# A change to a kernel

A Trainium2 kernel in raw Bass. Each change is traced through the code before it is run; then its result is given, and at the end why.

## The inputs

From the reference program:

~~~python
kernel_name = 'mk_adaln_d2_jaxref_r4_72da56'
~~~

The reference program's inputs, by name, type and shape:

~~~text
L0_attn_x: float32 [8, 1024, 256]
L0_attn_ln_gamma: float32 [256]
L0_attn_ln_beta: float32 [256]
L0_attn_light_qkv_w: float32 [256, 1536]
L0_attn_light_out_w: float32 [512, 256]
L0_attn_q_route_tok: float32 [256]
L0_attn_kv_route_tok: float32 [256]
L0_attn_heavy_gamma: float32 [256]
L0_attn_heavy_q_w: float32 [256, 512]
L0_attn_heavy_kv_w: float32 [8, 128, 256]
L0_attn_heavy_null_kv: float32 [2, 8, 64]
L0_attn_heavy_out_w: float32 [512, 256]
L0_attn_null_q_token: float32 [256]
L0_ffn_Win: float32 [256, 64]
L0_ffn_bin_: float32 [64]
L0_ffn_W1: float32 [64, 16]
L0_ffn_b1: float32 [64, 16]
L0_ffn_W2: float32 [64, 16]
L0_ffn_b2: float32 [64]
L0_ffn_Wout: float32 [64, 256]
L0_ffn_bout: float32 [256]
L0_c: float32 [8, 256]
L0_wmod: float32 [256, 1536]
L1_attn_Wq: float32 [256, 256]
L1_attn_Wk: float32 [256, 256]
L1_attn_Wv: float32 [256, 256]
L1_attn_q_gamma: float32 [16]
L1_attn_q_beta: float32 [16]
L1_attn_k_gamma: float32 [16]
L1_attn_k_beta: float32 [16]
L1_attn_Wo: float32 [256, 256]
L1_attn_bo: float32 [256]
L1_ffn_w1: float32 [1024, 256]
L1_ffn_b1: float32 [1024]
L1_ffn_w2: float32 [256, 1024]
L1_ffn_b2: float32 [256]
L1_c: float32 [8, 256]
L1_wmod: float32 [256, 1536]
~~~

## The kernel

This version passes the check below. Parts that the changes do not touch are left out, as marked.

~~~python
from contextlib import ExitStack
import math
import numpy as np
import concourse.bass as bass
from concourse import mybir
F32 = mybir.dt.float32
BF16 = mybir.dt.bfloat16
I32 = mybir.dt.int32
U32 = mybir.dt.uint32
ALU = mybir.AluOpType
ACT = mybir.ActivationFunctionType
AX_X = mybir.AxisListType.X
P = 128
B, N, D = 8, 1024, 256
T = N // P
KD = D // P
H0, DH = 8, 64
# ... lines 18 to 25 left out
NG = H1 // G1
# ... lines 27 to 30 left out
NH, TH = N // 2, T // 2
ZONE_B = 13648
# ... lines 33 to 37 left out
C_LNG, C_LNB, C_HG, C_BIN, C_W1, C_B1, C_W2, C_B2, C_FB1 = 0, 2, 4, 6, 7, 15, 23, 31, 32
NCOLS = 40
R_NULL, R_BOUT, R_BO, R_B2 = (i * D for i in range(4))
# ... lines 41 to 46 stand in the diff
    if dt != F32:
        v = v.bitcast(dt)
    names = " ".join(f"x{i}" for i in range(len(shape)))
    return v.rearrange(f"p ({names}) -> p {names}", **{f"x{i}": s for i, s in enumerate(shape)})
def zone(base, start):
    pos = [start]
    def view(shape, dt=F32):
        v = at(base, pos[0], shape, dt)
        pos[0] += int(np.prod(shape)) // (2 if dt == BF16 else 1)
        assert pos[0] <= ARENA
# ... lines 57 to 63 stand in the diff
PACE = {('light', 0): (1.88, 0.9), ('light', 1): (1.0, 1.1), ('att', 0): (1.79, 0.9, 0.72), ('att', 1): (1.0, 1.15, 0.72)}
FIRST = {('light', 0): (3.01, 0.54), ('light', 1): (1.2, 1.1)}
CHAIN_AHEAD = (12, 2)
# ... lines 67 to 69 left out
def steps_of(key):
    return STEPS[key[0] if key[0] in STEPS else (key[0], key[2])]
def pace_of(key, n, pace):
    if key[0] == "light":
        return (PACE if key[1] else FIRST)[key[0], key[2]][n >= (17, 12)[key[2]]]
    if key[0] == "att":
# ... lines 76 to 78 left out
def schedule():
    lanes, gate = [[], [], []], {}
    for b in range(B):
# ... lines 82 to 90 left out
        for q in range(4):
            light = ("light", b, q // 2)
# ... lines 93 to 103 left out
    def turn(lane):
        key = lanes[lane][0]
        n = done.get(key, 0)
        if n == 0 and not reached(gate.get(key, [])):
            return
        if (key[0] == "hnorm" or key[0] == "chain" and key[1] == 0 and key[2] < 2) and lag.setdefault(key, LAG) > 0:
            lag[key] -= 1
            return
        if key[0] == "chain" and key[2] == 3 and n == 41 and not reached([(("chain", key[1], 2), 42), (("att", key[1], 0), 22)]):
            return
        if key[0] == "mlp1" and key[2] == 0 and n == 1 and not reached([(("att", key[1], 0), steps_of(("att", key[1], 0)))]):
            return
        if key[0] == "light" and key[1] > 0 and key[2] == 0 and n == LOAD_STEP and not reached([(("heavy", key[1], 0), steps_of(("heavy", key[1], 0)))]):
            return
        order.append(key)
        done[key] = n + 1
        if n + 1 == steps_of(key):
            lanes[lane].pop(0)
    while any(lanes):
# ... lines 123 to 128 left out
        for lane in range(1, 3):
            if lanes[lane]:
                turn(lane)
    return order
def take(stages):
    live, left = {}, {}
    for key in ORDER:
        if key[0] not in stages:
            continue
        if key not in live:
            live[key], left[key] = stages[key[0]](key[1], key[2]), steps_of(key)
# ... lines 140 to 146 stand in the diff
        out.append(("k", m, c * NH + P, (c + 1) * NH + P))
        if c == 0:
            out.append(("k", m, 0, P))
    return out + [("v", j, 0, 0) for j in range(c, TH + 1)]
def on_act(n):
# ... lines 152 to 158 stand in the diff
def slot(c, g):
    return (NG * c + g) % 3
def group_loaded(b, c, g):
    before = sum(slot(*divmod(i, NG)) == slot(c, g) for i in range(NG * c + g + 1))
# ... lines 163 to 213 left out
def adaln_kernel(nc, a, out):
    ctx = ExitStack()
    with ctx:
# ... lines 217 to 227 left out
        ident = sb("ident", [P, P])
# ... lines 229 to 269 left out
        bank = [pb2[i // 2][:, i % 2, :] for i in range(8)]
# ... lines 271 to 304 left out
        with nc.Block() as block:
            @block.vector
            def _(v):
# ... lines 308 to 340 left out
                def modulate(u):
# ... lines 342 to 344 left out
                    v.tensor_tensor(x, x, mods[u // 4][:, u % 4, 1].unsqueeze(1).broadcast_to([P, T, D]), ALU.mult).then_inc(r_mul, 1)
# ... lines 346 to 384 left out
            def _(s):
# ... lines 386 to 390 left out
                def normalize(u, h):
                    _, _, rs, nb = r_small(u)
                    s.wait_ge(r_nb, u + 1)
                    for i in range(TH * h, TH * (h + 1)):
                        x = xs[u % XB][:, i]
                        ins = s.activation(x, x, ACT.Identity, scale=rs[:, i:i + 1], bias=nb[:, i:i + 1])
                    ins.then_inc(r_xhat, 1)
# ... lines 398 to 436 left out
            def _(t):
# ... lines 438 to 450 left out
                def turn(H):
                    u, h = divmod(H, 2)
                    t.wait_ge(r_xhat, H + 1)
                    for k in range(KD):
                        if H >= 2:
                            t.wait_ge(r_hTv if k else r_hTa, H - 1)
                        for i in range(TH):
                            mm = t.transpose(bank[2 * h + k][:, i * P:(i + 1) * P], xs[u % XB][:, TH * h + i, k * P:(k + 1) * P], ident[:, :])
                        mm.then_inc(r_turn, 1)
# ... lines 460 to 583 left out
        for _ in range(NITER):
# ... lines 585 to 627 left out
        with nc.Block() as block:
# ... lines 629 to 866 left out
            def _(s):
                s.preload_act_table_set("natural_log_exp_and_others")
                for it in range(1, NITER):
                    s.wait_ge(c_to_act, it)
                    s.activation(cex, cu, ACT.Exp, scale=1.0 / temper[it], bias=cm, accum_out=part).then_inc(sum_ready, 1)
                    s.wait_ge(sum_all, it)
                    s.activation(lns, bank[3][:, 0:1], ACT.Ln).then_inc(c_act, 1)
                    for n, (m, c0, nn) in enumerate(TURNS):
                        if TURN_STEP[n] + 1 == it:
# ... lines 876 to 878 left out
                            s.activation(dst, bank[6 + n % 2][:, 0:nn * P].rearrange("p (c q) -> p c q", q=P), ACT.Copy).then_inc(b_take, 1)
                s.wait_ge(c_to_act, NITER)
                s.activation(cex, cw, ACT.Exp, scale=-1.0).then_inc(c_act, 1)
            @block.tensor
            def _(t):
# ... lines 884 to 888 left out
                t.transpose(bank[1][0:1, 0:P], pmax, ident[:, :]).then_inc(c_pe, 1)
                take_vec()
                t.matmul(bank[2][:, 0:1], row, ident[0:1, 0:1], start=True, stop=True).then_inc(c_pe, 1)
# ... lines 892 to 914 left out
                t.transpose(bank[1][:, 0:P], cu, ident[:, :]).then_inc(c_pe, 1)
# ... lines 916 to 931 left out
        t_hT, a_hT, v_hT, p_zero, t_qkv, a_qkv, v_qkv, p_halo = (
            sem(n) for n in ("t_hT", "a_hT", "v_hT", "p_zero", "t_qkv", "a_qkv", "v_qkv", "p_halo"))
        t_s0, v_soft, a_exp0, v_rec0, p_norm0, t_turn0, a_pt, v_pt, t_pv0, a_on, t_o0, v_o0, p_o0 = (
            sem(n) for n in ("t_s0", "v_soft", "a_exp0", "v_rec0", "p_norm0", "t_turn0", "a_pt", "v_pt", "t_pv0", "a_on", "t_o0", "v_o0", "p_o0"))
# ... lines 936 to 944 left out
        ones_in, v_b3, t_mx, v_mx, v_nm, v_nms, t_row, v_row, t_s1, a_exp1, p_tri, t_pv1, a_og, t_og, v_rec1, v_oc, t_oc, a_oc, t_o1, v_o1, p_o1 = (
            sem(n) for n in ("ones_in", "v_b3", "t_mx", "v_mx", "v_nm", "v_nms", "t_row", "v_row", "t_s1", "a_exp1", "p_tri", "t_pv1", "a_og",
                             "t_og", "v_rec1", "v_oc", "t_oc", "a_oc", "t_o1", "v_o1", "p_o1"))
# ... lines 948 to 959 stand in the diff
        view = zone(arena, 0)
        qa = [view([G1, NH], BF16) for _ in range(3)]
        ka = [view([G1, N], BF16) for _ in range(2)] + [at(hTf, 0, [G1, N], BF16)]
        pp = [view([2, NH]) for _ in range(4)]
        ocT = view([KD, NH])
        og = [ocT[:, i] for i in range(2)]
        oc = view([TH, D])
        nm = [view([G1, TH, 3]) for _ in range(2)]
        nmf = [view([TH, G1]) for _ in range(2)]
        nms = [view([TH, 2, G1], BF16) for _ in range(2)]
        view = zone(arena, ZONE_B)
        qz = view([H0 // 2, 2, NQ])
        kh = view([H0 // 2, NQ + 1])
        vh = view([2, H0, DH])
        HB = ZONE_B + 4100
        view = zone(arena, HB)
# ... lines 976 to 979 left out
        view = zone(arena, HB)
# ... lines 981 to 985 left out
        class Lane:
            def __init__(self, j):
                z = ZONE_B + 4608 * j
                view = zone(arena, z)
                self.sT, self.rl, self.gT = view([2 * P]), [view([2 * P]) for _ in range(2)], view([2 * P])
                self.xpair = view([2, D])
                view = zone(arena, z)
# ... lines 993 to 1022 left out
        with nc.Block() as block:
            @block.tensor
            def _(t):
# ... lines 1026 to 1041 left out
                def light(b, c):
                    H = 2 * b + c
                    an = sum(QKV_A) * b + (QKV_A[0] if c else 0)
                    vn = sum(QKV_V) * b + (QKV_V[0] if c else 0)
                    for n, (kind, m, lo, hi) in enumerate(qkv_uses(c)):
                        if c == 0 and n == 0:
                            t.wait_ge(a_hT, 2 * b + 1)
# ... lines 1049 to 1054 stand in the diff
                        for w in left[bk]:
                            t.wait_ge(*w)
                        for k in range(KD):
                            if kind == "v":
                                mm = t.matmul(bank[bk], hT[:, k, (c * TH + m) * P:(c * TH + m + 1) * P], wqkv[:, k, 2 * HD:3 * HD],
                                              start=k == 0, stop=k == KD - 1)
                            else:
                                col0 = (m if kind == "q" else 4 + m) * P
                                mm = t.matmul(bank[bk][:, 0:hi - lo], wqkv[:, k, col0:col0 + P], hT[:, k, lo:hi],
# ... lines 1064 to 1111 stand in the diff
                        for j in range(4):
# ... lines 1113 to 1129 stand in the diff
                        if j % 2 == 0:
                            for w in left[bk]:
                                t.wait_ge(*w)
                        t.wait_ge(v_hrg, 4 * b + j + 1)
                        for k in range(KD):
                            mm = t.transpose(bank[bk][:, k * NQ + (j % 2) * P:k * NQ + (j % 2 + 1) * P], rg[:, j, k * P:(k + 1) * P], ident[:, :])
# ... lines 1136 to 1177 left out
                    def head_weigh(n):
                        half_, h = divmod(n, H0)
                        ob = bank[6][(h % 2) * DH:(h % 2 + 1) * DH, 3 * P:4 * P]
# ... lines 1181 to 1186 left out
                        t.matmul(ob, nullv[0:1, h, :], pth[n % 2][0:1, 2], start=False, stop=True, skip_group_check=True).then_inc(t_hpv, 1)
# ... lines 1188 to 1299 left out
                def att(b, c):
# ... lines 1301 to 1349 left out
                    def times_v(g, kt_):
# ... lines 1351 to 1354 left out
                        for h in range(G1):
# ... lines 1356 to 1362 left out
                            t.matmul(bank[3][32 * h:32 * h + HD1 + 1, q0:NH], v1[:, kt_, G1 * g + h, :], pp[pn % 4][:, h % 2, 0:w_],
                                     start=kt_ == 0, stop=kt_ >= TH * c, skip_group_check=True).then_inc(t_pv1, 1)
                        left[3] = [(a_og, (2 * b + c) * NG + g + 1)]
                    def normalize(g):
                        G = (2 * b + c) * NG + g
                        bk = max_bank()
                        for w in left[bk]:
                            t.wait_ge(*w)
                        t.wait_ge(a_og, G + 1)
                        for i in range(TH):
                            mm = t.transpose(bank[bk][:, i * P:(i + 1) * P], og[G % 2][:, i * P:(i + 1) * P], ident[:, :])
                        mm.then_inc(t_og, 1)
                        left[bk] = [(v_oc, G + 1)]
# ... lines 1376 to 1459 left out
            def _(v):
# ... lines 1461 to 1463 left out
                def turn_norm(b, c):
                    H = 2 * b + c
                    v.wait_ge(t_hT, 2 * H + 2)
                    v.tensor_scalar(hT[:, 1, WIN + c * NH:WIN + (c + 1) * NH], bank[2 * c + 1], cols[:, C_LNG + 1:C_LNG + 2], cols[:, C_LNB + 1:C_LNB + 2],
                                    ALU.mult, ALU.add).then_inc(v_hT, 1)
                def light(b, c):
                    H = 2 * b + c
                    tn = sum(QKV_T) * b + (QKV_T[0] if c else 0)
                    for n, (kind, m, lo, hi) in enumerate(qkv_uses(c)):
# ... lines 1473 to 1514 stand in the diff
                        v.wait_ge(gate01_in, 16 * (b + 1))
# ... lines 1516 to 1532 stand in the diff
                    for j in range(4):
                        v.wait_ge(g_in[j], 16 * (b + 1))
                        if j:
                            v.wait_ge(v_hss, 5 * b + j)
                        v.tensor_tensor_reduce(out=junk, in0=rg[:, j], in1=rg[:, j], scale=1.0, scalar=0.0, op0=ALU.mult, op1=ALU.add,
# ... lines 1538 to 1550 left out
                def heavy(b, _):
# ... lines 1552 to 1560 left out
                    for j in range(6):
                        yield
                        if j < 4:
# ... lines 1564 to 1572 left out
                            v.tensor_tensor(r2[:, :, hd:DH], x4[:, :, 0:hd], cs_(DH + hd, 2 * DH), ALU.mult).then_inc(v_hr2, 1)
# ... lines 1574 to 1585 left out
                    def head_invert(n):
                        sl = n % 4
# ... lines 1588 to 1590 left out
                        v.reciprocal(rch[:, sl:sl + 1], smh[:, sl:sl + 1]).then_inc(v_hrc, 1)
# ... lines 1592 to 1643 left out
                def chain(b, q):
# ... lines 1645 to 1675 left out
                    v.tensor_copy(L.gT, cols[:, C_B2:C_B2 + 1].broadcast_to([P, 2 * P])).then_inc(done, 1)
# ... lines 1677 to 1713 left out
                    def scale(i):
# ... lines 1715 to 1741 left out
                def att(b, c):
# ... lines 1743 to 1781 left out
                    def normalize(g):
                        G = (2 * b + c) * NG + g
                        ov = max_bank().rearrange("p (t h d) -> p t h d", h=G1, d=2 * HD1)
                        rc = small[:, 16 * (G % 2):16 * (G % 2) + 16].rearrange("p (t h) -> p t h", h=G1)
                        v.wait_ge(t_og, G + 1)
                        v.reciprocal(rc, ov[:, :, :, HD1]).then_inc(v_rec1, 1)
                        v.wait_ge(v_rec1, G + 1)
                        if g == 0 and G:
                            v.wait_ge(p_o1, TH * (2 * b + c))
                        v.tensor_tensor(oc[:, :, g * G1 * HD1:(g + 1) * G1 * HD1].rearrange("p t (h d) -> p t h d", d=HD1),
                                        ov[:, :, :, 0:HD1], rc.unsqueeze(3).broadcast_to([P, TH, G1, HD1]), ALU.mult).then_inc(v_oc, 1)
# ... lines 1793 to 1851 left out
            def _(s):
# ... lines 1853 to 1860 left out
                def turn_norm(b, c):
                    H = 2 * b + c
                    s.wait_ge(t_hT, 2 * H + 1)
                    s.activation(hT[:, 0, WIN + c * NH:WIN + (c + 1) * NH], bank[2 * c], ACT.Identity, scale=cols[:, C_LNG:C_LNG + 1],
                                 bias=cols[:, C_LNB:C_LNB + 1]).then_inc(a_hT, 1)
                def light(b, c):
                    H = 2 * b + c
                    tn = sum(QKV_T) * b + (QKV_T[0] if c else 0)
                    for n, (kind, m, lo, hi) in enumerate(qkv_uses(c)):
# ... lines 1870 to 1922 stand in the diff
                        s.wait_ge(split_out[1][1], 16 * SPLIT_DMAS * b)
                    for j in range(4):
                        if j % 2:
                            s.wait_ge(t_hx, 4 * b + j + 1)
                            for k in range(KD):
                                ins = s.activation(nT[:, j // 2, k], bank[6 + j // 2][:, k * NQ:(k + 1) * NQ], ACT.Copy, scale=cols[:, C_HG + k:C_HG + k + 1])
                            ins.then_inc(a_nT, 1)
                        yield
                    def turn_qk(j):
# ... lines 1932 to 1934 left out
                        if j < 2:
                            s.wait_ge(v_hset, b + 1)
                            s.activation(qz[0:DH, :, 0, q0:q0 + P], bv[0:DH], ACT.Copy)
                            s.activation(qz[DH:P, :, 1, q0:q0 + P], bv[DH:P], ACT.Copy).then_inc(a_hqkT, 1)
                        else:
                            s.activation(kh[:, :, 1 + q0:1 + q0 + P], bv, ACT.Copy).then_inc(a_hqkT, 1)
                    for j in range(6):
                        yield
                        if j < 4:
                            s.wait_ge(t_hp, 6 * b + j + 1)
                            s.wait_ge(v_hss, 5 * b + 5)
                            s.activation(hqk[:, j], bank[7], ACT.Copy, scale=DH ** -0.5 if j < 2 else 1.0).then_inc(a_hqk, 1)
# ... lines 1947 to 1949 left out
                    def head_scores(n):
                        sl = n % 4
# ... lines 1952 to 1957 left out
                        s.activation(ph[sl], bank[7][:, 0:NQ + 1], ACT.Exp, bias=mxh[:, n:n + 1], accum_out=smh[:, sl:sl + 1]).then_inc(a_hexp, 1)
                    def head_weigh(n):
                        half_, h = divmod(n, H0)
                        if h % 2:
# ... lines 1962 to 1964 left out
                            s.activation(otT[:, h // 2], bank[6][:, 3 * P:4 * P], ACT.Copy).then_inc(a_ho, 1)
# ... lines 1966 to 1972 left out
                def norm_half(b, c, banks):
# ... lines 1974 to 1977 left out
                    s.activation(hT2[:, 0], bank[banks[0]], ACT.Identity, scale=modc[:, 5 * KD, b:b + 1], bias=modc[:, 4 * KD, b:b + 1]).then_inc(a_n2, 1)
                    yield
                    yield
                def chain(b, q):
# ... lines 1982 to 1984 left out
                    def turned(op, m):
                        s.wait_ge(t_chain[j], nth(CHAIN_T, n, op + "_n2"))
                        for k in range(KD):
                            ins = s.activation(L.hT2[:, k], bank[chain_bank(c, j, op + "_n2")][:, k * D:(k + 1) * D], ACT.Identity,
                                               scale=modc[:, (m + 1) * KD + k, b:b + 1], bias=modc[:, m * KD + k, b:b + 1])
                        ins.then_inc(done, 1)
# ... lines 1991 to 1996 left out
                    s.activation(L.sT, bank[chain_bank(c, j, "win")][:, 0:2 * P], ACT.Identity, bias=cols[:, C_BIN:C_BIN + 1]).then_inc(done, 1)
                    yield
                    s.wait_ge(done, nth(CHAIN_A, n, "s"))
                    for k in range(INNER // 2):
                        if k >= 2:
                            s.wait_ge(v_chain[j], nth(CHAIN_V, n, f"g{k - 1}"))
                        s.activation(L.rl[k % 2], L.sT, ACT.Relu, scale=cols[:, C_W1 + k:C_W1 + k + 1], bias=cols[:, C_B1 + k:C_B1 + k + 1]).then_inc(done, 1)
# ... lines 2004 to 2009 left out
                    for i in range(2):
                        s.wait_ge(t_chain[j], nth(CHAIN_T, n, f"qk{i}"))
                        s.activation(L.QC[:, i], bank[chain_bank(c, j, f"qk{i}")], ACT.Copy).then_inc(done, 1)
# ... lines 2013 to 2017 left out
                    s.activation(L.hs, L.hs, ACT.Ln, scale=1.0 / HD1, bias=eps5[:, 0:1]).then_inc(done, 1)
                    yield
                    s.wait_ge(done, nth(CHAIN_A, n, "ln"))
                    s.activation(L.hs, L.hs, ACT.Exp, scale=-0.5).then_inc(done, 1)
# ... lines 2022 to 2024 left out
                    def high(i):
                        s.wait_ge(t_chain[j], nth(CHAIN_T, n, f"sp{i}"))
                        s.activation(L.parts[0][:, 2 * i:2 * i + 2], bank[chain_bank(c, j, f"sp{i}")].rearrange("p (m n) -> p m n", m=2), ACT.Copy).then_inc(done, 1)
                    def middle(i):
                        s.wait_ge(v_chain[j], nth(CHAIN_V, n, f"rr{i}"))
                        s.activation(L.parts[1][:, 2 * i:2 * i + 2], L.T1.rearrange("p t (m n) -> p (t m) n", n=2 * P)[:, 2 * i:2 * i + 2], ACT.Copy).then_inc(done, 1)
# ... lines 2031 to 2040 left out
                def att(b, c):
                    def score(g, kt_, h):
# ... lines 2043 to 2048 left out
                        s.activation(pp[pn % 4][:, h % 2, 0:w_], bank[n % 3][:, 0:w_], ACT.Exp).then_inc(a_exp1, 1)
                    def take_out(g):
                        G = (2 * b + c) * NG + g
                        s.wait_ge(t_pv1, score_no(b, c, g, TH * (c + 1) - 1, G1 - 1) + 1)
                        if G >= 2:
                            s.wait_ge(t_og, G - 1)
                        if g < 2:
                            s.wait_ge(t_o1, TH * (2 * b + c))
                        s.activation(og[G % 2], bank[3], ACT.Copy).then_inc(a_og, 1)
# ... lines 2058 to 2071 left out
                    for k in range(KD):
                        s.wait_ge(t_oc, 2 * (2 * b + c) + k + 1)
                        s.wait_ge(t_og, (2 * b + c + 1) * NG)
                        uses = NG * (len(fills(c)) + 2) + k + 1
                        s.activation(ocT[:, k], bank[MAX_BANKS[uses % 2]], ACT.Copy).then_inc(a_oc, 1)
# ... lines 2077 to 2079 left out
                def mlp1(b, c):
# ... lines 2081 to 2085 left out
                    for m in range(FT):
                        s.wait_ge(t_w1, FT * H + m + 1)
                        gelu_tables[0] = True
                        s.activation(g1[:, m], bank[banks[m % len(banks)]], ACT.Gelu,
                                     bias=cols[:, C_FB1 + m:C_FB1 + m + 1]).then_inc(a_g, 1)
# ... lines 2091 to 2094 left out
                take({"start": start, "light": light, "heavy": heavy, "chain": chain, "att": att, "mlp1": mlp1})
            @block.gpsimd
            def _(g):
                def start(b, _):
                    if b:
# ... lines 2100 to 2137 stand in the diff
                        g.wait_ge(split_out[1][0], 16 * SPLIT_DMAS * b)
                        g.wait_ge(p_chain[1], nth(CHAIN_P, 2 * b - 1, "lo1"))
                    for j in range(4):
# ... lines 2141 to 2158 left out
                def heavy(b, _):
# ... lines 2160 to 2163 left out
                    for j in range(6):
                        yield
                        if j < 4:
# ... lines 2167 to 2171 left out
                            g.tensor_tensor(r, x4, ropeg[:, j, 0:DH].unsqueeze(1).broadcast_to([P, H0, DH]), ALU.mult).then_inc(p_hrot, 1)
                        yield
                    def head_normalize(n):
                        sl = n % 4
                        g.wait_ge(v_hrc, 16 * b + n + 1)
                        g.tensor_tensor(ph[sl], ph[sl], rch[:, sl:sl + 1].broadcast_to([P, NQ + 1]), ALU.mult).then_inc(p_hn, 1)
# ... lines 2178 to 2198 left out
                def add_bias(b, c, bias, gate):
# ... lines 2200 to 2202 left out
                    g.tensor_tensor(btmp, bias, gate, ALU.mult).then_inc(p_btmp, 1)
                    g.wait_ge(p_btmp, q + 1)
                    g.tensor_tensor(x, x, btmp.unsqueeze(1).broadcast_to([P, TH, D]), ALU.add).then_inc(p_bias, 1)
                    g.wait_ge(p_bias, q + 1)
                def chain(b, q):
# ... lines 2208 to 2211 left out
                    def statistics(op, bias):
# ... lines 2213 to 2218 left out
                        g.tensor_tensor(x, x, bias.unsqueeze(1).broadcast_to([P, 2, D]), ALU.add).then_inc(done, 1)
# ... lines 2220 to 2303 left out
            def _(sp):
                def load_x(b, c):
                    sp.dma_start(xt[:, TH * c:TH * c + TH, :], a["x"][b:b + 1, c * NH:(c + 1) * NH].rearrange("o (t p) d -> p (o t) d", p=P)).then_inc(x_in[c], 16)
                def load_gates(b, lo, hi, landed):
                    sp.dma_start(gates[:, lo:hi, :], mod_d[b:b + 1, :].rearrange("o (j d) -> o j d", d=D)[:, 2 + 3 * lo:3 * hi:3, :].partition_broadcast(P)).then_inc(landed, 16)
                def load_group(b, c, g):
# ... lines 2310 to 2314 left out
                    if i >= 3:
                        sp.wait_ge(t_pv1, score_no(b, *divmod(i - 3, NG), TH * ((i - 3) // NG + 1) - 1, G1 - 1) + 1)
                    landed = slot_in[slot(c, g)]
                    sp.dma_start(qa[slot(c, g)][0:KS], split_q[heads, :, :, c * NH:(c + 1) * NH].rearrange("h d r n -> (d r) h n")).then_inc(landed, 16)
                    sp.dma_start(ka[slot(c, g)][0:KS, :, 0:(c + 1) * NH],
                                 split_k[heads, :, :, 0:(c + 1) * NH].rearrange("h d r n -> (d r) h n")).then_inc(landed, 16)
# ... lines 2321 to 2324 left out
                def begin(b, _):
# ... lines 2326 to 2338 left out
                def hrows(b, _):
# ... lines 2340 to 2348 left out
                    sp.dma_start(heavy_d.rearrange("(t p) d -> p t d", p=P), nullg.unsqueeze(1).broadcast_to([P, T, D])).then_inc(fill_in, 16)
# ... lines 2350 to 2357 left out
                def light(b, c):
# ... lines 2359 to 2499 left out
~~~

## The check

Each version is built for the chip and then run in the instruction-level simulator with its race detector on. The run must end, and the outputs must be finite and agree with the reference within bounds. A version can fail by a data race, a semaphore race, a deadlock, NaN or inf, wrong values, a read of memory that it has not written, or a refusal by the build. The simulator fills memory that was never written with NaN and refuses most reads of bytes that still belong to an earlier tile.

## Change 1, to the kernel above

~~~diff
--- before.py
+++ after.py
@@ -41,6 +41,7 @@
 R_GB = 4 * D
 NROWS = R_GB + 4 * HD1
 UNITS = TH * H0 // 2
+PAIRS = UNITS // 2
 def at(base, start, shape, dt=F32):
     n = int(np.prod(shape))
     v = base[:, start:start + (n if dt != BF16 else n // 2)]
@@ -57,7 +58,7 @@
         return v
     return view
 STEPS = {
-    "begin": 1, "start": 1, ("light", 0): 17 + 2 * (UNITS + 6), ("light", 1): 12 + 2 * (UNITS + 6),
+    "begin": 1, "start": 1, ("light", 0): 17 + 4 * (PAIRS + 3), ("light", 1): 12 + 4 * (PAIRS + 3),
     ("att", 0): 12 + 6 + 1 + 16 + 2 + 6, ("att", 1): 28 + 10 + 1 + 32 + 2 + 6,
     "hrows": 16, "heavy": 58, "chain": 42, ("mlp1", 0): 24, ("mlp1", 1): 24, "hnorm": 10,
 }
@@ -140,7 +141,10 @@
         next(live[key])
         left[key] -= 1
         if left[key] == 0:
-            assert next(live[key], None) is None, key
+            r = 0
+            while next(live[key], 1) is None:
+                r += 1
+            assert r == 0, ("OVER", key, r, [k for k in stages])
 def qkv_uses(c):
     out = [("q", m, c * NH + WIN, (c + 1) * NH + WIN) for m in range(4)]
     for m in range(4):
@@ -152,7 +156,7 @@
     return (n + 1) % 2 == 1
 def qkv_counts(c):
     uses = qkv_uses(c)
-    return (sum(k == "q" or on_act(n) for n, (k, *_) in enumerate(uses)), sum(k == "q" or not on_act(n) for n, (k, *_) in enumerate(uses)))
+    return (sum(on_act(n) for n in range(len(uses))), sum(not on_act(n) for n in range(len(uses))))
 QKV_A, QKV_V = ([qkv_counts(c)[i] for c in range(2)] for i in range(2))
 QKV_T = [len(qkv_uses(c)) for c in range(2)]
 SLOT_LOADS = [sum((NG * c + g) % 3 == s for c in range(2) for g in range(NG)) for s in range(3)]
@@ -948,12 +952,11 @@
         row_in = [sem(f"row_in{j}") for j in range(2)]
         t_w1, a_g, t_w2, v_w2, p_w2 = (sem(n) for n in ("t_w1", "a_g", "t_w2", "v_w2", "p_w2"))
         view = zone(arena, 0)
-        qt = view([H0 // 2, 2, NH])
+        qt = view([H0 // 2, NH])
         kt = view([H0 // 2, NH + 2 * WIN])
         vt = view([TH + 1, H0, DH])
-        sm = [view([2, 2 * P]) for _ in range(2)]
-        pm = [view([2, 2 * P]) for _ in range(3)]
-        pt = [view([4, P]) for _ in range(2)]
+        ps = [view([2, 2 * P]) for _ in range(6)]
+        pt = [view([4, P]) for _ in range(4)]
         onT = view([H0 // 2, P])
         xadd = view([D])
         nmx, sml, rcl = (small[:, o:o + 8] for o in (32, 40, 48))
@@ -1049,6 +1052,7 @@
                             t.wait_ge(v_hT, 2 * b + 1)
                         if c == 0 and n == 4:
                             yield from turn_norm(b, 1)
+                            t.wait_ge(p_zero, b + 1)
                             t.wait_ge(a_hT, 2 * b + 2)
                             t.wait_ge(v_hT, 2 * b + 2)
                         bk = (4, 2, 3)[n % 3]
@@ -1064,48 +1068,51 @@
                                               start=k == 0, stop=k == KD - 1)
                         mm.then_inc(t_qkv, 1)
                         left[bk] = []
-                        if kind == "q" or on_act(n):
+                        if on_act(n):
                             an += 1
                             left[bk].append((a_qkv, an))
-                        if kind == "q" or not on_act(n):
+                        else:
                             vn += 1
                             left[bk].append((v_qkv, vn))
                         yield
                     t.wait_ge(a_qkv, an)
                     t.wait_ge(v_qkv, vn)
-                    t.wait_ge(p_zero, 2 * (b + 1))
                     if c == 1:
                         t.wait_ge(p_halo, 2 * (b + 1))
-                    def scores(n):
-                        i, p_ = divmod(n, H0 // 2)
-                        bk = n % 2
-                        for w in left[bk]:
-                            t.wait_ge(*w)
+                    def scores(m):
                         for j in range(2):
-                            mm = t.matmul(bank[bk][:, j * 2 * P:(j + 1) * 2 * P], qt[:, p_, j, i * P:(i + 1) * P], kt[:, p_, i * P:i * P + 2 * P],
-                                          start=True, stop=True)
+                            for w in left[j]:
+                                t.wait_ge(*w)
+                        for n in (2 * m, 2 * m + 1):
+                            i, p_ = divmod(n, H0 // 2)
+                            for j in range(2):
+                                mm = t.matmul(bank[j][:, (n % 2) * 2 * P:(n % 2 + 1) * 2 * P], qt[j * DH:(j + 1) * DH, p_, i * P:(i + 1) * P],
+                                              kt[j * DH:(j + 1) * DH, p_, i * P:i * P + 2 * P], start=True, stop=True)
                         mm.then_inc(t_s0, 1)
-                        left[bk] = [(v_soft, UNITS * H + n + 1)]
+                        for j in range(2):
+                            left[j] = [(v_soft, UNITS * H + 2 * m + 2)]
                     def turn(n):
+                        u = UNITS * H + n
                         for w in left[2]:
                             t.wait_ge(*w)
-                        t.wait_ge(p_norm0, UNITS * H + n + 1)
+                        t.wait_ge(p_norm0, u + 1)
                         for j in range(4):
-                            mm = t.transpose(bank[2][:, j * P:(j + 1) * P], pm[n % 3][:, j // 2, (j % 2) * P:(j % 2 + 1) * P], ident[:, :])
+                            mm = t.transpose(bank[2][:, j * P:(j + 1) * P], ps[u % 6][:, j // 2, (j % 2) * P:(j % 2 + 1) * P], ident[:, :])
                         mm.then_inc(t_turn0, 1)
-                        left[2] = [(a_pt if n % 2 else v_pt, (UNITS * H + n) // 2 + 1)]
-                    def weigh(n):
-                        i, p_ = divmod(n, H0 // 2)
-                        ob = 3 + i % 2
-                        if p_ == 0:
-                            for w in left[ob]:
-                                t.wait_ge(*w)
-                        t.wait_ge(a_pt if n % 2 else v_pt, (UNITS * H + n) // 2 + 1)
-                        for blk in range(2):
-                            for j in range(2):
-                                mm = t.matmul(bank[ob][j * DH:(j + 1) * DH, p_ * P:(p_ + 1) * P], vt[:, i + blk, 2 * p_ + j, :], pt[n % 2][:, 2 * j + blk],
-                                              start=blk == 0, stop=blk == 1, skip_group_check=True)
-                        mm.then_inc(t_pv0, 1)
+                        left[2] = [(a_pt if n % 2 else v_pt, u // 2 + 1)]
+                    def weigh(m):
+                        for n in (2 * m, 2 * m + 1):
+                            i, p_ = divmod(n, H0 // 2)
+                            ob = 3 + i % 2
+                            if p_ == 0:
+                                for w in left[ob]:
+                                    t.wait_ge(*w)
+                            t.wait_ge(a_pt if n % 2 else v_pt, (UNITS * H + n) // 2 + 1)
+                            for blk in range(2):
+                                for j in range(2):
+                                    mm = t.matmul(bank[ob][j * DH:(j + 1) * DH, p_ * P:(p_ + 1) * P], vt[:, i + blk, 2 * p_ + j, :], pt[n % 4][:, 2 * j + blk],
+                                                  start=blk == 0, stop=blk == 1, skip_group_check=True)
+                            mm.then_inc(t_pv0, 1)
                     def project(i):
                         ob = 3 + i % 2
                         t.wait_ge(a_on, TH * H + i + 1)
@@ -1113,17 +1120,27 @@
                             mm = t.matmul(bank[ob][:, 0:D], onT[:, j], wlo[:, j, :], start=j == 0, stop=j == 3)
                         mm.then_inc(t_o0, 1)
                         left[ob] = [(v_o0, TH * H + i + 1)]
-                    for n in range(UNITS + 6):
-                        if n < UNITS:
-                            scores(n)
-                        if 0 <= n - 3 < UNITS:
-                            turn(n - 3)
-                        yield
-                        if 0 <= n - 4 < UNITS:
-                            weigh(n - 4)
-                        if n >= 8 and n % 4 == 0:
-                            project(n // 4 - 2)
-                        yield
+                    for m in range(PAIRS + 2):
+                        if m >= 2:
+                            turn(2 * m - 4)
+                        yield
+                        if m < PAIRS:
+                            scores(m)
+                        if m >= 3:
+                            weigh(m - 3)
+                        yield
+                        if m >= 2:
+                            turn(2 * m - 3)
+                        yield
+                        if m >= 5 and m % 2:
+                            project((m - 5) // 2)
+                        yield
+                    weigh(PAIRS - 1)
+                    yield
+                    project(TH - 1)
+                    yield
+                    yield
+                    yield
                 def heavy(b, _):
                     for j in range(4):
                         bk = 6 + j // 2
@@ -1473,42 +1490,42 @@
                         if c == 0 and n == 4:
                             turn_norm(b, 1)
                         bk = (4, 2, 3)[n % 3]
-                        if kind == "q":
-                            v.wait_ge(t_qkv, tn + n + 1)
-                            v.wait_ge(p_zero, 2 * (b + 1))
-                            v.tensor_scalar(qt[DH:P, m, 1, :], bank[bk][DH:P], DH ** -0.5, None, ALU.mult).then_inc(v_qkv, 1)
-                        elif not on_act(n):
+                        if not on_act(n):
                             v.wait_ge(t_qkv, tn + n + 1)
                             if c == 1:
                                 v.wait_ge(p_halo, 2 * (b + 1))
-                            if kind == "k":
+                            if kind == "q":
+                                v.tensor_scalar(qt[:, m], bank[bk], DH ** -0.5, None, ALU.mult).then_inc(v_qkv, 1)
+                            elif kind == "k":
                                 v.tensor_copy(kt[:, m, lo - c * NH:hi - c * NH], bank[bk][:, 0:hi - lo]).then_inc(v_qkv, 1)
                             else:
                                 v.tensor_copy(vt[:, m, :, 0:DH], bank[bk].rearrange("p (h d) -> p h d", d=DH)).then_inc(v_qkv, 1)
                         yield
                     def soften(n):
-                        i, sl = n // (H0 // 2), n % 4
+                        i, sl, u = n // (H0 // 2), n % 4, UNITS * H + n
                         mk = wmask[:, 0 if (c, i) == (0, 0) else 2 if (c, i) == (1, TH - 1) else 1]
-                        v.wait_ge(t_s0, UNITS * H + n + 1)
-                        if H or n >= 2:
-                            v.wait_ge(a_exp0, UNITS * H + n - 1)
+                        v.wait_ge(t_s0, u // 2 + 1)
+                        if u >= 4:
+                            v.wait_ge(a_exp0, u - 3)
+                        if u >= 6:
+                            v.wait_ge(t_turn0, u - 5)
                         for j in range(2):
                             ins = v.tensor_tensor_reduce(
-                                out=sm[n % 2][:, j], in0=bank[n % 2][:, j * 2 * P:(j + 1) * 2 * P], in1=mk, scale=-1.0, scalar=3e38,
+                                out=ps[u % 6][:, j], in0=bank[j][:, (n % 2) * 2 * P:(n % 2 + 1) * 2 * P], in1=mk, scale=-1.0, scalar=3e38,
                                 op0=ALU.add, op1=ALU.min, accum_out=nmx[:, 2 * sl + j:2 * sl + j + 1])
                         ins.then_inc(v_soft, 1)
                     def turned(n):
-                        if n % 2 == 0:
-                            v.wait_ge(t_turn0, UNITS * H + n + 1)
-                            if H or n >= 2:
-                                v.wait_ge(t_pv0, UNITS * H + n - 1)
-                            v.tensor_copy(pt[n % 2].rearrange("p c q -> p (c q)"), bank[2]).then_inc(v_pt, 1)
-                    def invert(n):
-                        sl = n % 4
-                        v.wait_ge(a_exp0, UNITS * H + n + 1)
-                        if H or n >= 4:
-                            v.wait_ge(p_norm0, UNITS * H + n - 3)
-                        v.reciprocal(rcl[:, 2 * sl:2 * sl + 2], sml[:, 2 * sl:2 * sl + 2]).then_inc(v_rec0, 1)
+                        u = UNITS * H + n
+                        v.wait_ge(t_turn0, u + 1)
+                        if u >= 4:
+                            v.wait_ge(t_pv0, u - 3)
+                        v.tensor_copy(pt[n % 4].rearrange("p c q -> p (c q)"), bank[2]).then_inc(v_pt, 1)
+                    def invert(m):
+                        w = PAIRS * H + m
+                        v.wait_ge(a_exp0, 2 * w + 2)
+                        if w >= 2:
+                            v.wait_ge(p_norm0, 2 * w - 2)
+                        v.reciprocal(rcl[:, 4 * (m % 2):4 * (m % 2) + 4], sml[:, 4 * (m % 2):4 * (m % 2) + 4]).then_inc(v_rec0, 1)
                     def project(i):
                         t_ = TH * H + i
                         v.wait_ge(t_o0, t_ + 1)
@@ -1516,17 +1533,26 @@
                         if t_:
                             v.wait_ge(p_o0, t_)
                         v.tensor_tensor(xadd, bank[3 + i % 2][:, 0:D], gates[:, 0], ALU.mult).then_inc(v_o0, 1)
-                    for n in range(UNITS + 6):
-                        if n < UNITS:
-                            soften(n)
-                        if 0 <= n - 3 < UNITS:
-                            turned(n - 3)
-                        if 0 <= n - 1 < UNITS:
-                            invert(n - 1)
-                        yield
-                        if n >= 8 and n % 4 == 0:
-                            project(n // 4 - 2)
-                        yield
+                    for m in range(PAIRS + 2):
+                        if m >= 2:
+                            turned(2 * m - 4)
+                        if 1 <= m <= PAIRS:
+                            invert(m - 1)
+                        yield
+                        if m < PAIRS:
+                            soften(2 * m)
+                        yield
+                        if m < PAIRS:
+                            soften(2 * m + 1)
+                        yield
+                        if m >= 5 and m % 2:
+                            project((m - 5) // 2)
+                        yield
+                    yield
+                    project(TH - 1)
+                    yield
+                    yield
+                    yield
                 def hrows(b, _):
                     for _ in range(5):
                         yield
@@ -1870,53 +1896,56 @@
                         if c == 0 and n == 4:
                             turn_norm(b, 1)
                         bk = (4, 2, 3)[n % 3]
-                        if kind == "q":
-                            s.wait_ge(t_qkv, tn + n + 1)
-                            s.wait_ge(p_zero, 2 * (b + 1))
-                            s.activation(qt[0:DH, m, 0, :], bank[bk][0:DH], ACT.Copy, scale=DH ** -0.5).then_inc(a_qkv, 1)
-                        elif on_act(n):
+                        if on_act(n):
                             s.wait_ge(t_qkv, tn + n + 1)
                             if c == 1:
                                 s.wait_ge(p_halo, 2 * (b + 1))
-                            if kind == "k":
+                            if kind == "q":
+                                s.activation(qt[:, m], bank[bk], ACT.Copy, scale=DH ** -0.5).then_inc(a_qkv, 1)
+                            elif kind == "k":
                                 s.activation(kt[:, m, lo - c * NH:hi - c * NH], bank[bk][:, 0:hi - lo], ACT.Copy).then_inc(a_qkv, 1)
                             else:
                                 s.activation(vt[:, m, :, 0:DH], bank[bk].rearrange("p (h d) -> p h d", d=DH), ACT.Copy).then_inc(a_qkv, 1)
                         yield
                     def soften(n):
-                        sl = n % 4
-                        s.wait_ge(v_soft, UNITS * H + n + 1)
-                        if H or n >= 3:
-                            s.wait_ge(t_turn0, UNITS * H + n - 2)
-                        if H or n >= 4:
-                            s.wait_ge(v_rec0, UNITS * H + n - 3)
+                        sl, u = n % 4, UNITS * H + n
+                        s.wait_ge(v_soft, u + 1)
+                        if u >= 4:
+                            s.wait_ge(v_rec0, u // 2 - 1)
                         for j in range(2):
                             exp_tables()
-                            ins = s.activation(pm[n % 3][:, j], sm[n % 2][:, j], ACT.Exp, bias=nmx[:, 2 * sl + j:2 * sl + j + 1], scale=-1.0,
+                            ins = s.activation(ps[u % 6][:, j], ps[u % 6][:, j], ACT.Exp, bias=nmx[:, 2 * sl + j:2 * sl + j + 1], scale=-1.0,
                                                accum_out=sml[:, 2 * sl + j:2 * sl + j + 1])
                         ins.then_inc(a_exp0, 1)
                     def turned(n):
-                        if n % 2:
-                            s.wait_ge(t_turn0, UNITS * H + n + 1)
-                            if H or n >= 2:
-                                s.wait_ge(t_pv0, UNITS * H + n - 1)
-                            s.activation(pt[n % 2].rearrange("p c q -> p (c q)"), bank[2], ACT.Copy).then_inc(a_pt, 1)
-                    def weigh(n):
-                        i, p_ = divmod(n, H0 // 2)
-                        if p_ == H0 // 2 - 1:
-                            s.wait_ge(t_pv0, UNITS * H + n + 1)
-                            if H or i:
-                                s.wait_ge(t_o0, TH * H + i)
-                            s.activation(onT.rearrange("p c q -> p (c q)"), bank[3 + i % 2], ACT.Copy).then_inc(a_on, 1)
-                    for n in range(UNITS + 6):
-                        if n < UNITS:
-                            soften(n)
-                        if 0 <= n - 3 < UNITS:
-                            turned(n - 3)
-                        yield
-                        if 0 <= n - 4 < UNITS:
-                            weigh(n - 4)
-                        yield
+                        u = UNITS * H + n
+                        s.wait_ge(t_turn0, u + 1)
+                        if u >= 4:
+                            s.wait_ge(t_pv0, u - 3)
+                        s.activation(pt[n % 4].rearrange("p c q -> p (c q)"), bank[2], ACT.Copy).then_inc(a_pt, 1)
+                    def take_out(i):
+                        s.wait_ge(t_pv0, UNITS * H + (i + 1) * (H0 // 2))
+                        if H or i:
+                            s.wait_ge(t_o0, TH * H + i)
+                        s.activation(onT.rearrange("p c q -> p (c q)"), bank[3 + i % 2], ACT.Copy).then_inc(a_on, 1)
+                    for m in range(PAIRS + 2):
+                        yield
+                        if m < PAIRS:
+                            soften(2 * m)
+                        yield
+                        if m >= 2:
+                            turned(2 * m - 3)
+                        if m < PAIRS:
+                            soften(2 * m + 1)
+                        yield
+                        if m >= 4 and m % 2 == 0:
+                            take_out((m - 4) // 2)
+                        yield
+                    take_out(TH - 1)
+                    yield
+                    yield
+                    yield
+                    yield
                 def heavy(b, _):
                     if b:
                         s.wait_ge(p_w2, TH * (2 * b - 1))
@@ -2100,38 +2129,44 @@
                         g.wait_ge(t_o1, 2 * TH * b)
                     g.memset(hT[:, :, 0:WIN], 0.0)
                     g.memset(hT[:, :, WIN + N:NPAD], 0.0).then_inc(p_zero, 1)
-                    g.wait_ge(p_zero, 2 * b + 1)
-                    g.memset(qt[0:DH, :, 1], 0.0)
-                    g.memset(qt[DH:P, :, 0], 0.0).then_inc(p_zero, 1)
-                    g.wait_ge(p_zero, 2 * (b + 1))
+                    g.wait_ge(p_zero, b + 1)
                     g.wait_ge(gate2_in, 16 * (b + 1))
                     g.tensor_tensor(gbias[:, 1], rows[:, R_BO:R_BO + D], gates[:, 2], ALU.mult).then_inc(p_bias2, 1)
                     yield
                 def light(b, c):
                     H = 2 * b + c
                     if c == 1:
-                        g.wait_ge(t_s0, UNITS * H)
+                        g.wait_ge(t_s0, PAIRS * H)
                         g.tensor_copy(kt[:, :, 0:P], kt[:, :, NH:NH + P]).then_inc(p_halo, 1)
                         g.wait_ge(t_pv0, UNITS * H)
                         g.tensor_copy(vt[:, 0], vt[:, TH]).then_inc(p_halo, 1)
                     for _ in qkv_uses(c):
                         yield
                     def normalize(n):
-                        sl = n % 4
-                        g.wait_ge(v_rec0, UNITS * H + n + 1)
-                        g.tensor_tensor(pm[n % 3], pm[n % 3], rcl[:, 2 * sl:2 * sl + 2].unsqueeze(2).broadcast_to([P, 2, 2 * P]), ALU.mult).then_inc(p_norm0, 1)
+                        sl, u = n % 4, UNITS * H + n
+                        g.wait_ge(v_rec0, u // 2 + 1)
+                        g.tensor_tensor(ps[u % 6], ps[u % 6], rcl[:, 2 * sl:2 * sl + 2].unsqueeze(2).broadcast_to([P, 2, 2 * P]), ALU.mult).then_inc(p_norm0, 1)
                     def project(i):
                         g.wait_ge(v_o0, TH * H + i + 1)
                         g.wait_ge(x_in[c], 16 * (b + 1))
                         x = xt[:, TH * c + i]
                         g.tensor_tensor(x, x, xadd, ALU.add).then_inc(p_o0, 1)
-                    for n in range(UNITS + 6):
-                        if 0 <= n - 1 < UNITS:
-                            normalize(n - 1)
-                        yield
-                        if n >= 8 and n % 4 == 0:
-                            project(n // 4 - 2)
-                        yield
+                    for m in range(PAIRS + 2):
+                        if 1 <= m <= PAIRS:
+                            normalize(2 * m - 2)
+                        yield
+                        if 1 <= m <= PAIRS:
+                            normalize(2 * m - 1)
+                        yield
+                        yield
+                        if m >= 5 and m % 2:
+                            project((m - 5) // 2)
+                        yield
+                    yield
+                    project(TH - 1)
+                    yield
+                    yield
+                    yield
                 def hrows(b, _):
                     if b:
                         g.wait_ge(t_n2, 4 * b - 2)
~~~

### Trace

1. The hunks in order.
   - `PAIRS = UNITS // 2`.
   - `STEPS` for light.
   - The end check in `take`.
   - `qkv_counts`.
   - Arena views: `qt` halved, `sm`/`pm` replaced by six `ps`, `pt` doubled to four.
   - PE: `p_zero` wait moved to n == 4; q evacuated by one engine; scores per pair in banks 0/1; turn in bank 2; weigh and project in banks 3/4.
   - DVE: soften, turned, invert, project.
   - ACT: in-place exp, turned, take_out.
   - GpSimd: one `p_zero` increment per batch, `t_s0` halo count, normalize, project.

2. Step counts. TH = 4 and H0 = 8 give UNITS 16 and PAIRS 8. The old light length is 17 + 2·22 = 61; the new one is 17 + 4·11 = 61. The loop gives 10·4 = 40 yields on each engine, and each tail gives four, so 44. PE's tail is weigh, yield, project, three yields; ACT's is take_out and four yields. `r == 0` holds, so the new assertion is quiet.

3. Space in floats, zone 0: qt 2048, kt 2560 (to 4608), vt 2560 (to 7168), ps 3072 (to 10240), pt 2048 (to 12288), onT 512 (to 12800), xadd 256 (to 13056). `ZONE_B` is 13648; the old sum was 13568. It fits.

4. qkv. `on_act(n)` is true for even n. With c = 0, 17 uses give ACT 9 and DVE 8; with c = 1, 12 give 6 and 6. PE's `an`/`vn` branch on the same predicate as the two evacuators, and the bases use `QKV_A`/`QKV_V`, so the counts agree. Bank 4 of n = 0 is reused at n = 3 after `left[4]`, which names ACT alone; ACT is now its only reader.

5. Is the zeroed halo of hT still ordered? `p_zero` now rises to b+1 per batch. q reads hT from WIN on; with P = 2·WIN, the k uses are the first to touch 0:WIN, and they start at n = 4, after `t.wait_ge(p_zero, b + 1)`. The removed qt memsets matter no longer, because both halves of `qt[:, m]` are written from a full bank.

6. Removing `p_zero` from the q writers also removes a link to `t_o1`. Does a q copy overwrite att data of batch b-1? qt spans 0 to 2048. The printed sizes (`ov` with h=G1 and d=2·HD1, 16 columns of rc) give G1 = 4, so that is `qa[0]` and `qa[1]`, read by PE matmuls. The copy waits on `t_qkv` from a later PE matmul, and the Trainium skill's TensorE page states that matmuls start and complete in program order. That closes it if att of b-1 precedes light of b in `ORDER`, as the shared arena needs; the lane lines are left out.

7. scores(m) as operands: K = 64 at partition 0 or 64 for both qt and kt, M = 128, 256 columns. j selects bank 0 or 1. Could row tiles collide in a bank? The skill's PSUM page forbids different row tiles in one bank at once; here each row tile has its own bank. Each matmul starts and stops its own group, so clearing bits loses nothing.

8. Reuse of banks 0/1: `left[j] = v_soft, UNITS*H + 2m + 2`. For m = 0, H = 0 that is 2, after soften(0) and soften(1); scores(1) waits for it. DVE needs `t_s0` ≥ u//2+1: u = 0, 1 need 1, u = 14, 15 need 8, u = 16 needs 9. One increment per pair meets this.

9. The ps ring, `u % 6`. soften(6) writes slot 0 after `t_turn0` ≥ 1, the transpose of u = 0; GpSimd's normalize of it precedes that through `p_norm0`. At H = 1, n = 0, u = 16 takes slot 4 and waits for 11, the transpose of u = 10, also slot 4. ACT exponentiates in place after `v_soft` ≥ u+1.

10. The small rings. nmx slot u%4 is rewritten after `a_exp0` ≥ u-3. sml slots are rewritten after `v_rec0` ≥ u//2-1: for u = 4, 1, the inversion of pair 0. rcl of pair w is rewritten after `p_norm0` ≥ 2w-2: for w = 2, 2, units 0 and 1. normalize(u) needs `v_rec0` ≥ u//2+1, and invert incremented once per pair supplies it.

11. pt has four slots. `turned` waits `t_pv0` ≥ u-3, and weigh still increments once per unit. Bank 2 alternates DVE (even) and ACT (odd); `left[2]` names the right one with u//2+1.

12. Can a cycle form?
   - Trip m = 0: scores(0), soften(0), soften(1), both exps.
   - m = 1: invert(0), normalize(0), normalize(1).
   - m = 2: turn(0) and turned(0) in slot 0, turn(1) and ACT's turned(1) in slot 2.
   - m = 5: turn(6), scores(5), weigh(2), turn(7), project(0). weigh(2) needs turned(4) and turned(5) from m = 4.
   - m = 9: turn(14), weigh(6), turn(15), project(2); then weigh(7), project(3).
   - soften(2m+1) needs the transpose of 2m-5, PE's slot 2 at m-1.
   - take_out(i) at m = 2i+4 slot 3 follows weigh(2i+1) in slot 1. weigh(4) at m = 7 reuses bank 3 after project(0) at m = 5.

   Every wait points to an earlier slot, or to another engine in the same slot without a loop.

13. The new overlay: xadd (12800–13056) and onT lie in att's oc (12288–13312). xadd was at 13312 over nm. Does DVE's oc write race with GpSimd's last read of xadd? nm is produced before the scores that lead to oc, and the old overlay already required that first nm write to follow `p_o0`; the oc write comes later in the chain. The reverse direction passes through GpSimd's `p_norm0` before any onT or xadd write.

14. The halo copy waits `t_s0` ≥ PAIRS·H and `t_pv0` ≥ UNITS·H, matching the new and old rates. Unseen: the chain gates on light's steps (projections 0 to 2 now fall at 23, 31, 39 against 17, 25, 33; the last stays at 41), and the waits in `load_group`, whose `ka[0]` now covers part of vt. Nothing printed shows either one broken.

15. Weighing: no printed count or ring fails. The riskiest new access is soften's write to `ps[u % 6]`, closed by `v.wait_ge(t_turn0, u - 5)`. The remaining exposure is in the unprinted gates and loads, where a deadlock or race could arise. The forecast is a pass.

Verdict before the run: it passes the check (chance of passing: 77 in 100).

### Result

The version passed the check.

## Why change 1 passed

A near version deadlocked:

~~~text
DeadlockException: Deadlock detected!
simulate(): machine quiescent with 17 timeline(s) still parked — deadlock:
  Core 0: PL waits for an instruction of its own.
  Core 0: PL is stuck at I-44615 (EventSemaphore, just before kernel.py:2134): p_zero (Sem192) is 1 and must be >= 2. PL I-45149 (Memset, kernel.py:2131) would add 1, but comes 294 instructions after this wait, on the same engine; 6 more instructions would add to it.
  Core 0: PE is stuck at I-2481 (EventSemaphore, just before kernel.py:1089): v_qkv (Sem195) is 7 and must be >= 8. DVE I-24389 (TensorCopy, kernel.py:1502) would add 1, but comes 3 instructions after I-24386, where DVE is stuck; 104 more instructions would add to it.
[cut]
~~~

From that version to this one:

~~~diff
--- before.py
+++ after.py
@@ -2130,5 +2130,5 @@
                     g.memset(hT[:, :, 0:WIN], 0.0)
                     g.memset(hT[:, :, WIN + N:NPAD], 0.0).then_inc(p_zero, 1)
-                    g.wait_ge(p_zero, 2 * (b + 1))
+                    g.wait_ge(p_zero, b + 1)
                     g.wait_ge(gate2_in, 16 * (b + 1))
                     g.tensor_tensor(gbias[:, 1], rows[:, R_BO:R_BO + D], gates[:, 2], ALU.mult).then_inc(p_bias2, 1)
~~~

The easiest break was the recount of `p_zero`. The diff removes the two `qt` memsets with their increment, so each batch raises `p_zero` once, at `g.memset(hT[:, :, WIN + N:NPAD], 0.0).then_inc(p_zero, 1)`. Every threshold must then be b+1. GpSimd waits `g.wait_ge(p_zero, b + 1)`, and PE waits `t.wait_ge(p_zero, b + 1)` at n == 4, ahead of the k matmuls that first read the zeroed columns 0:WIN. The old PE wait for `2 * (b + 1)` ahead of the scores is gone.

The near version kept `g.wait_ge(p_zero, 2 * (b + 1))` on GpSimd, the one line that differs. In batch 0 it asks for 2 while one increment has run. The message says so: "p_zero (Sem192) is 1 and must be >= 2". The next increment, I-45149, lies 294 instructions later on the same engine, so GpSimd waits for itself. PE is stuck at `v_qkv` 7 of 8, and 8 is DVE's count for the first half (17 uses, odd n). DVE is itself stuck at I-24386, likely downstream of GpSimd; the cut message does not name its wait.

The rule comes from the code: a wait on an engine's own semaphore needs its full count from instructions issued earlier or from other engines.

On a chip. No chip run of this version is shown, and a pass in the simulator leaves that open.

The trace in hindsight. The forecast was right. Step 5 comes nearest: "`p_zero` now rises to b+1 per batch" and PE's wait at n == 4 are correct, but GpSimd's own `g.wait_ge(p_zero, b + 1)`, the line whose near form deadlocked, is not checked there or in step 12. The recounts agree: 61 and 44 steps, 13056 floats, 9 and 8 uses, ring thresholds, projections at 23, 31, 39 and 41. Steps 6, 13 and 14 rest partly on left-out lines: the lane order, the writes of nm, and the chain gates and `load_group` waits. The pass settles those doubts for the checker.

To carry over. When a change removes one of several increments of a semaphore per batch, recompute every wait on it, including the wait of the engine that increments it, with the value reached in batch 0.
